# A change to a kernel

A Trainium2 kernel in Tile for eight cores. Each change is traced through the code before it is run; then its result is given, and at the end why.

## The reference

~~~python
import numpy as np
import jax
import jax.numpy as jnp
def _softmax(x, axis=-1):
    return jax.nn.softmax(x, axis=axis)
def _gelu(x):
    return jax.nn.gelu(x, approximate=True)
def _silu(x):
    return jax.nn.silu(x)
def _sigmoid(x):
    return jax.nn.sigmoid(x)
def _layernorm(x, axis=-1, eps=1e-05):
    m = jnp.mean(x, axis=axis, keepdims=True)
    v = jnp.var(x, axis=axis, keepdims=True)
    return (x - m) / jnp.sqrt(v + eps)
def _scatter_add(tgt, idx, src, axis=0):
    return tgt.at[idx].add(src)
def _segment_sum(src, seg, n):
    return jax.ops.segment_sum(src, seg, n)
kernel_name = 'mk_cond_resid_d2_seqx_r2_f672d7'
def setup_float32(seed: int=0):
    np.random.seed(seed)
    _w = jnp.asarray
    def _rec_inputs():
        import jax
        import jax.numpy as jnp
        _rk = jax.random.key(0)
        x = -0.000125 + 0.9999 * jax.random.normal(jax.random.fold_in(_rk, 1), (16, 512, 512), jnp.float32)
        _lenS = 512 - jax.random.randint(jax.random.fold_in(_rk, 7), (16,), 0, max(1, 512 // 4) + 1, jnp.int32)
        _lenS2 = 512 - jax.random.randint(jax.random.fold_in(_rk, 8), (16,), 0, max(1, 512 // 4) + 1, jnp.int32)
        cond_1024 = -0.00493535 + 1.00056 * jax.random.normal(jax.random.fold_in(_rk, 11), (16, 512), jnp.float32)
        return (x, cond_1024)
    x, cond_1024 = _rec_inputs()
    def _L0_cond_setup():
        import jax, jax.numpy as jnp
        import numpy as np
        import math
        N, T, D, H = (64, 256, 512, 512)
        key = jax.random.key(0)
        k1, k2, k3, k4 = jax.random.split(key, 4)
        x = jax.random.normal(k1, (N, T, D), dtype=jnp.float32)
        h0 = jax.random.normal(k2, (N, H), dtype=jnp.float32)
        Wx = jax.random.normal(k3, (D, 4 * H), dtype=jnp.float32) / math.sqrt(D)
        Wh = jax.random.normal(k4, (H, 4 * H), dtype=jnp.float32) / math.sqrt(H)
        b = jnp.zeros((4 * H,), dtype=jnp.float32)
        return {'x': x, 'h0': h0, 'Wx': Wx, 'Wh': Wh, 'b': b}
    _L0_cond_all = _L0_cond_setup()
    _L0_cond_in = {k: v for k, v in _L0_cond_all.items() if k in ('Wx', 'Wh', 'b')}
    del _L0_cond_all
    def _L1_cond_setup():
        import jax, jax.numpy as jnp
        import numpy as np
        N, T, D, H = (128, 256, 512, 512)
        key = jax.random.key(0)
        k1, k2, k3, k4 = jax.random.split(key, 4)
        x = jax.random.normal(k1, (N, T, D), dtype=jnp.float32)
        h0 = jax.random.normal(k2, (N, H), dtype=jnp.float32)
        Wx = jax.random.normal(k3, (D, H), dtype=jnp.float32) / np.sqrt(D)
        Wh = jax.random.normal(k4, (H, H), dtype=jnp.float32) / np.sqrt(H)
        b = jnp.zeros((H,), dtype=jnp.float32)
        return {'x': x, 'h0': h0, 'Wx': Wx, 'Wh': Wh, 'b': b}
    _L1_cond_all = _L1_cond_setup()
    _L1_cond_in = {k: v for k, v in _L1_cond_all.items() if k in ('Wx', 'Wh', 'b')}
    del _L1_cond_all
    return {'x': x, 'cond_1024': cond_1024, 'L0_cond_Wx': _L0_cond_in['Wx'], 'L0_cond_Wh': _L0_cond_in['Wh'], 'L0_cond_b': _L0_cond_in['b'], 'L1_cond_Wx': _L1_cond_in['Wx'], 'L1_cond_Wh': _L1_cond_in['Wh'], 'L1_cond_b': _L1_cond_in['b']}
def reference_float32(x, cond_1024, L0_cond_Wx, L0_cond_Wh, L0_cond_b, L1_cond_Wx, L1_cond_Wh, L1_cond_b):
    import jax
    import jax.numpy as jnp
    def _L0_cond_ref(x, h0, Wx, Wh, b):
        import jax, jax.numpy as jnp
        import numpy as np
        import math
        N, T, D, H = (64, 256, 512, 512)
        Hdim = h0.shape[1]
        c0 = jnp.zeros_like(h0)
        xW = jnp.einsum('ntd,dk->tnk', x, Wx) + b
        def step(carry, xw_t):
            prev_h, prev_c = carry
            a = xw_t + prev_h @ Wh
            i = jax.nn.sigmoid(a[:, :Hdim])
            f = jax.nn.sigmoid(a[:, Hdim:2 * Hdim])
            o = jax.nn.sigmoid(a[:, 2 * Hdim:3 * Hdim])
            g = jnp.tanh(a[:, 3 * Hdim:])
            next_c = f * prev_c + i * g
            next_h = o * jnp.tanh(next_c)
            return ((next_h, next_c), next_h)
        _, hs = jax.lax.scan(step, (h0, c0), xW)
        return jnp.transpose(hs, (1, 0, 2))
    def _L1_cond_ref(x, h0, Wx, Wh, b):
        import jax, jax.numpy as jnp
        import numpy as np
        N, T, D, H = (128, 256, 512, 512)
        xW = jnp.einsum('ntd,dh->tnh', x, Wx) + b
        def step(h, xw_t):
            h_next = jnp.tanh(h @ Wh + xw_t)
            return (h_next, h_next)
        _, hs = jax.lax.scan(step, h0, xW)
        return jnp.swapaxes(hs, 0, 1)
    x = x + _L0_cond_ref(x, cond_1024, L0_cond_Wx, L0_cond_Wh, L0_cond_b)
    x = x + _L1_cond_ref(x, cond_1024, L1_cond_Wx, L1_cond_Wh, L1_cond_b)
    return x
_drawn_inputs = setup_float32
def setup_float32(seed=0):
    import zlib
    import numpy as np
    out = dict(_drawn_inputs(seed))
    spreads = {'L0_cond_b': (0.0, 0.1), 'L1_cond_b': (0.0, 0.1)}
    factors = {}
    for name, (base, spread) in spreads.items():
        noise = np.random.default_rng([zlib.crc32(name.encode()), seed]).standard_normal(out[name].shape)
        drawn = base * np.exp(spread * noise) if base else spread * noise
        out[name] = jnp.asarray(drawn.astype(out[name].dtype))
    for name, factor in factors.items():
        out[name] = (out[name] * factor).astype(out[name].dtype)
    return out
def setup_inputs():
    return {k: jnp.asarray(v).astype(jnp.bfloat16) for k, v in setup_float32(0).items()}
def reference(**inputs):
    out = reference_float32(**{k: v.astype(jnp.float32) for k, v in inputs.items()})
    return jax.tree.map(lambda v: v.astype(jnp.bfloat16), out)
~~~

## The kernel

This version passes the check below. Lines that stand in the diff are not repeated here, as marked.

~~~python
# ... lines 1 to 41 stand in the diff
        "cond_1024": (("core_b", "hbm"), None),
    }
class Streams:
    def __init__(self, tc, tag, engines):
        self.engines = engines
# ... lines 47 to 179 stand in the diff
            bank = B[m]
            free = {"g": ("Ag", j, t - 1), "f": ("Ao", j, t - 1), "o": ("Af", j, t)}[ty]
# ... lines 182 to 188 stand in the diff
            for n, g in enumerate(gates):
                c = COL[g] + j * 128
                d = ((t - lo) * 2 + SLOT[g] % 2) * NB
                fin_mm = last and n == len(gates) - 1
                end = fin_mm and t == hi - 1 and ty != "f"
                l0.add("pe", ("P" + ty, j, t), [("H", k, t - 1), free], lambda d=d, c=c, end=end: pe.matmul(
                    bank[:, d:d + NB], Wh0[:, k, c:c + 128], hid(t - 1, k), start=False, stop=end, skip_group_check=True), signal=fin_mm)
        def l0_ew(kind, j, t):
            p, q = t % 2, (t + 1) % 2
            gi = GI[j][p][:]
            by3 = gi.rearrange("p (d b three) -> p d b three", d=2, three=3)
            C3 = Ct[j][p][:].rearrange("p (b three) -> p b three", three=3)[:, :, 2]
            Cp = Ct[j][q][:].rearrange("p (b three) -> p b three", three=3)[:, :, 2]
            F, O, TT = FO[j][p][:, 0:NB], FO[j][p][:, NB:2 * NB], Tt[j][p]
# ... lines 203 to 211 stand in the diff
                l0.add("act", (kind, j, t), [("Po", j, t)], lambda: act.activation(O, B[4 + j][:, df + NB:df + 2 * NB], AF.Sigmoid))
            elif kind == "T":
                l0.add("act", (kind, j, t), [("S", j, t)], lambda: act.activation(TT[:], C3, AF.Tanh, scale=0.5))
            elif kind == "M":
                l0.add("dve", (kind, j, t), [("Af", j, t), ("S", j, t - 1)], lambda: dve.tensor_tensor(by3[:, 1, :, 2], F, Cp, ALU.mult))
            elif kind == "S":
                l0.add("dve", (kind, j, t), [("M", j, t), ("Ag", j, t)], lambda: dve.tensor_tensor_scan(
# ... lines 219 to 317 stand in the diff
~~~

## The check

Each version is built for the chip and then run in the instruction-level simulator with its race detector on. The run must end, and the outputs must be finite and agree with the reference within bounds. A version can fail by a data race, a semaphore race, a deadlock, NaN or inf, wrong values, a read of memory that it has not written, or a refusal by the build. The simulator fills memory that was never written with NaN and refuses most reads of bytes that still belong to an earlier tile. Tile gives a tile its slot at its first write; tiles of one tag take their slots in the order in which the code first writes them, while other ready work may be reordered; a deadlock over slots is found when the kernel is built.

## Change 1, to the kernel above

~~~diff
--- before.py
+++ after.py
@@ -1,41 +1,47 @@
 import concourse.bass as bass
 import concourse.tile as tile
 from concourse import mybir
-from concourse.kernels.custom_comms.mesh import tile_mesh_allgather_device
+from concourse.kernels.custom_comms.operand import get_peer_info
+from concourse.libnrt import ArmIdentity
+from concourse.masks import make_identity
 AF = mybir.ActivationFunctionType
 ALU = mybir.AluOpType
 BF = mybir.dt.bfloat16
 F32 = mybir.dt.float32
-GROUPS = [list(range(8))]
 NB = 4
 T = 512
-TB = 64
-NBLK = T // TB
-LAG = 2
+XB = 32
+NXB = T // XB
+GROUPS = [32] * 14 + [16] * 3 + [8, 4, 4]
+START = [sum(GROUPS[:i]) for i in range(len(GROUPS))]
+NG = len(GROUPS)
+NSB = 4
+XCHUNKS = [(1, 4), (4, 8), (8, 12), (12, 16)]
 ORDER = [
-    ("g", 2, 0, 0), ("g", 2, 3, 0), ("f", 2, 0, 0), ("g", 2, 2, 0), ("f", 2, 2, 0), ("f", 2, 3, 0), ("f", 0, 2, 0),
-    ("f", 0, 1, 0), ("f", 0, 0, 0), ("g", 0, 2, 0), ("g", 0, 0, 0), ("f", 3, 2, 0), ("g", 3, 0, 0), ("g", 3, 2, 0),
-    ("f", 0, 3, 0), ("f", 1, 2, 0), ("f", 1, 0, 0), ("f", 3, 0, 0), ("g", 1, 2, 0), ("g", 1, 0, 0), ("f", 3, 1, 0),
-    ("f", 1, 3, 0), ("g", 1, 3, 0), ("f", 3, 3, 0), ("g", 3, 3, 0), ("f", 1, 1, 0), ("f", 2, 1, 0), ("g", 0, 3, 0),
-    ("o", 1, 2, 0), ("o", 0, 2, 0), ("o", 3, 2, 0), ("o", 2, 2, 0), ("o", 1, 0, 0), ("g", 3, 1, 0), ("g", 1, 1, 0),
-    ("g", 0, 1, 0), ("g", 2, 1, 0), ("o", 2, 0, 0), ("o", 0, 0, 0), ("o", 3, 0, 0), ("o", 3, 1, 0), ("o", 0, 3, 0),
-    ("o", 2, 3, 0), ("o", 3, 3, 0), ("o", 2, 1, 0), ("o", 1, 1, 0), ("o", 1, 3, 0), ("o", 0, 1, 0),
+    ("g", 1, 1, 0), ("f", 1, 0, 0), ("g", 1, 0, 0), ("g", 1, 3, 0), ("f", 1, 1, 0), ("f", 1, 3, 0), ("f", 0, 0, 0),
+    ("g", 0, 0, 0), ("f", 0, 1, 0), ("g", 0, 1, 0), ("f", 0, 2, 0), ("f", 3, 1, 0), ("g", 3, 1, 0), ("g", 3, 0, 0),
+    ("f", 3, 3, 0), ("f", 3, 0, 0), ("f", 2, 1, 0), ("f", 1, 2, 0), ("f", 2, 0, 0), ("g", 2, 1, 0), ("f", 3, 2, 0),
+    ("g", 2, 0, 0), ("g", 3, 3, 0), ("f", 0, 3, 0), ("g", 2, 3, 0), ("f", 2, 3, 0), ("f", 2, 2, 0), ("g", 0, 3, 0),
+    ("o", 0, 1, 0), ("o", 1, 1, 0), ("o", 2, 1, 0), ("o", 3, 1, 0), ("o", 0, 0, 0), ("g", 1, 2, 0), ("g", 3, 2, 0),
+    ("g", 0, 2, 0), ("g", 2, 2, 0), ("o", 2, 0, 0), ("o", 1, 0, 0), ("o", 3, 0, 0), ("o", 1, 2, 0), ("o", 3, 2, 0),
+    ("o", 1, 3, 0), ("o", 3, 3, 0), ("o", 0, 3, 0), ("o", 2, 3, 0), ("o", 0, 2, 0), ("o", 2, 2, 0),
 ]
 SELF_LAST = [
-    1, 0, 1, 1,
+    1, 1, 0, 1,
 ]
 ACT_ORDER = [
-    ("Ao", 1, -1), ("T", 1, -1), ("Af", 2, 0), ("Af", 0, 0), ("Ag", 2, 0), ("Ag", 0, 0), ("Af", 3, 0),
-    ("Af", 1, 0), ("Ag", 3, 0), ("Ao", 2, 0), ("T", 2, 0), ("T", 0, 0), ("Ag", 1, 0), ("Ao", 0, 0),
+    ("Ao", 2, -1), ("T", 2, -1), ("Af", 1, 0), ("Af", 0, 0), ("Ag", 1, 0), ("Ag", 0, 0), ("Af", 3, 0),
+    ("Af", 2, 0), ("Ag", 3, 0), ("Ao", 1, 0), ("T", 1, 0), ("T", 0, 0), ("Ag", 2, 0), ("Ao", 0, 0),
     ("T", 3, 0), ("Ao", 3, 0),
 ]
 DVE_ORDER = [
-    ("H", 3, -1), ("H", 1, -1), ("M", 2, 0), ("M", 0, 0), ("S", 2, 0), ("S", 0, 0), ("M", 3, 0),
-    ("M", 1, 0), ("S", 3, 0), ("H", 2, 0), ("S", 1, 0), ("H", 0, 0),
+    ("H", 3, -1), ("H", 2, -1), ("M", 1, 0), ("M", 0, 0), ("S", 1, 0), ("S", 0, 0), ("M", 3, 0),
+    ("M", 2, 0), ("S", 3, 0), ("H", 1, 0), ("S", 2, 0), ("H", 0, 0),
 ]
 SLOT = {"g": 0, "i": 1, "f": 2, "o": 3}
 RG = 16
 COL = {"i": 0, "f": 512, "o": 1024, "g": 1536}
+ARMS = 128
 def input_shard_spec():
     return {
         "x": (("core_b", "hbm"), None, None),
@@ -47,133 +53,143 @@
         self.sem = {e: tc.alloc_semaphore(f"{tag}_{e}") for e in engines}
         self.count = {e: 0 for e in engines}
         self.pos = {}
-        self.seen = {e: {o: 0 for o in engines} for e in engines}
         self.ops = {e: [] for e in engines}
     def add(self, e, key, waits, fn, signal=True, own_last=False):
         if signal:
             self.count[e] += 1
-            self.pos[key] = (e, self.count[e])
+            self.pos[key] = (self.sem[e], self.count[e])
         self.ops[e].append((waits, fn, signal, own_last))
     def emit(self, e):
         eng = self.engines[e]
+        seen = {}
         for waits, fn, signal, own_last in self.ops[e]:
             need = {}
             for key in waits:
-                if key in self.pos:
-                    o, n = self.pos[key]
-                    if n > self.seen[e][o]:
-                        need[o] = max(need.get(o, 0), n)
-            for o, n in need.items():
-                self.seen[e][o] = n
-            items = sorted(need.items(), key=lambda it: (it[0] != e) != own_last)
-            for o, n in items[:-1]:
-                eng.wait_ge(self.sem[o], n)
+                sem, n = key[1:] if key[0] == "ext" else self.pos.get(key, (None, 0))
+                if n > seen.get(id(sem), 0):
+                    need[id(sem)] = (sem, max(n, need.get(id(sem), (sem, 0))[1]))
+            items = sorted(need.values(), key=lambda it: (it[0] is not self.sem[e]) != own_last)
+            for sem, n in items:
+                seen[id(sem)] = n
+            for sem, n in items[:-1]:
+                eng.wait_ge(sem, n)
             ins = fn()
             if items:
-                o, n = items[-1]
-                ins.wait_op(self.sem[o], n, "sem-ge")
+                ins.wait_op(items[-1][0], items[-1][1], "sem-ge")
             if signal:
                 ins.then_inc(self.sem[e], 1)
-        self.ops[e] = []
 def kernel(tc, ins, outs):
     nc = tc.nc
-    pe, act, dve = nc.tensor, nc.scalar, nc.vector
+    pe, act, dve, pool, sp = nc.tensor, nc.scalar, nc.vector, nc.gpsimd, nc.sync
     out = outs[0]
     pid = nc.partition_id()
-    with tc.sbuf_pool(name="sb", bufs=1) as sb, tc.psum_pool(name="ps", bufs=1) as ps:
+    with tc.sbuf_pool(name="sb", bufs=1) as sb, tc.psum_pool(name="ps", bufs=1) as ps, \
+            tc.tile_pool(name="dram", bufs=1, space=bass.MemoryType.DRAM) as dr:
         Wh0 = sb.tile([128, 4, 2048], BF, name="Wh0")
+        Wx0 = sb.tile([128, 4, 2048], BF, name="Wx0")
         Wh1 = sb.tile([128, 4, 512], BF, name="Wh1")
         Wx1 = sb.tile([128, 4, 512], BF, name="Wx1")
         ident = sb.tile([128, 128], BF, name="ident")
         ones = sb.tile([128, 128], BF, name="ones")
         b1m = sb.tile([128, 512], BF, name="b1m")
+        b0r = sb.tile([16, 128], BF, name="b0r")
+        b0f = sb.tile([128, 16], F32, name="b0f")
+        c0r = sb.tile([NB, 512], BF, name="c0r")
         c0T = sb.tile([128, 4, NB], BF, name="c0T")
-        xT = sb.tile([128, 4, NB, T], BF, name="xT")
+        xs0 = sb.tile([128, 512], BF, name="xs0")
+        xs = sb.tile([128, NXB, 512], BF, name="xs")
+        xT0 = sb.tile([128, 4, NB, XB], BF, name="xT0")
+        xT = sb.tile([128, NXB, 4, NB, XB], BF, name="xT")
         xW = sb.tile([128, T, 4, 16], BF, name="xW")
-        mine = [sb.tile([128, TB * 16], BF, name=f"mine{i}") for i in range(3)]
-        recv = [sb.tile([128, 8, TB * 16], BF, name=f"recv{i}") for i in range(2)]
-        hin = [sb.tile([128, TB * 16], BF, name=f"hin{i}") for i in range(3)]
-        x1 = sb.tile([128, TB, 16], BF, name="x1")
-        h1 = [sb.tile([128, TB, 16], BF, name=f"h1_{i}") for i in range(2)]
-        y = sb.tile([128, 4, NB, TB], BF, name="y")
+        Ht = sb.tile([128, T * 16], BF, name="Ht")
+        x1 = [sb.tile([128, 32, 16], BF, name=f"x1_{i}") for i in range(2)]
+        h1 = [sb.tile([128, 32, 16], BF, name=f"h1_{i}") for i in range(2)]
+        y = [sb.tile([128, 4, NB, 32], BF, name=f"y_{i}") for i in range(2)]
+        yt = [sb.tile([4 * n, 512], BF, name=f"yt{g}") for g, n in enumerate(GROUPS)]
+        gath = [dr.tile([3, 4 * n, 512], BF, name=f"gath{g}") if g < NG - NSB else sb.tile([4 * n, 3, 512], BF, name=f"gath{g}")
+                for g, n in enumerate(GROUPS)]
         GI = [[sb.tile([128, 24], F32, name=f"GI{j}{p}") for p in range(2)] for j in range(4)]
         FO = [[sb.tile([128, 2 * NB], F32, name=f"FO{j}{p}") for p in range(2)] for j in range(4)]
         Ct = [[sb.tile([128, 12], F32, name=f"C{j}{p}") for p in range(2)] for j in range(4)]
         Tt = [[sb.tile([128, NB], F32, name=f"T{j}{p}") for p in range(2)] for j in range(4)]
         B = [ps.tile([128, 512], F32, name=f"B{i}") for i in range(8)]
-        from concourse.masks import make_identity
+        for b in range(NB):
+            act.dma_start(out=xs0[b * XB:(b + 1) * XB, :], in_=ins["x"][b, 0:XB, :])
+        Wx_v = ins["L0_cond_Wx"][:, :].rearrange("(k p) c -> p k c", p=128)
+        Wh_v = ins["L0_cond_Wh"][:, :].rearrange("(k p) c -> p k c", p=128)
+        for q in range(4):
+            sp.dma_start(out=Wx0[:, q, :], in_=Wx_v[:, q, :])
+        act.dma_start(out=b0r[:], in_=ins["L0_cond_b"][:].rearrange("(m p) -> m p", p=128))
+        act.dma_start(out=c0r[:], in_=ins["cond_1024"][:, :])
+        for q in range(4):
+            sp.dma_start(out=Wh0[:, q, :], in_=Wh_v[:, q, :])
         make_identity(nc, ident[:])
-        nc.gpsimd.memset(ones[:], 1.0)
-        nc.gpsimd.memset(b1m[:], 0.0)
-        for m in mine:
-            nc.gpsimd.memset(m[:], 0.0)
         for j in range(4):
             for p in range(2):
-                nc.gpsimd.memset(Ct[j][p][:], 0.0)
-                nc.gpsimd.memset(GI[j][p][:], 0.0)
-                nc.gpsimd.memset(GI[j][p][:].rearrange("p (d b three) -> p d b three", d=2, three=3)[:, 0, :, 1], 1.0)
-                nc.gpsimd.memset(GI[j][p][:].rearrange("p (d b three) -> p d b three", d=2, three=3)[:, 1, :, 0], 1.0)
-        with tc.sbuf_pool(name="setup", bufs=1) as su:
-            xs = su.tile([128, 4, NB, 512], BF, name="xs")
-            Wx0 = su.tile([128, 4, 2048], BF, name="Wx0")
-            b0 = su.tile([128, 16], BF, name="b0")
-            b0f = su.tile([128, 16], F32, name="b0f")
-            for q in range(4):
-                eng = nc.sync if q % 2 == 0 else nc.scalar
-                eng.dma_start(out=xs[:, q, :, :], in_=ins["x"][:, q * 128:(q + 1) * 128, :].rearrange("b p d -> p b d"))
-            nc.sync.dma_start(out=Wx0[:], in_=ins["L0_cond_Wx"][:, :].rearrange("(k p) c -> p k c", p=128))
-            nc.scalar.dma_start(out=Wh0[:], in_=ins["L0_cond_Wh"][:, :].rearrange("(k p) c -> p k c", p=128))
-            nc.sync.dma_start(out=Wh1[:], in_=ins["L1_cond_Wh"][:, :].rearrange("(k p) c -> p k c", p=128))
-            nc.scalar.dma_start(out=Wx1[:], in_=ins["L1_cond_Wx"][:, :].rearrange("(k p) c -> p k c", p=128))
-            nc.sync.dma_start(out=b1m[0:1, :], in_=ins["L1_cond_b"][:].unsqueeze(0))
-            with nc.allow_non_contiguous_dma("small transposed loads"):
-                nc.sync.dma_start(out=b0[:], in_=ins["L0_cond_b"][:].rearrange("(m p) -> p m", p=128))
-                for b in range(NB):
-                    nc.scalar.dma_start(out=c0T[:, :, b], in_=ins["cond_1024"][b, :].rearrange("(k p) -> p k", p=128))
-            dve.tensor_copy(b0f[:], b0[:])
-            dve.tensor_scalar_mul(b0f[:, 0:4], b0f[:, 0:4], 0.5)
-            nc.gpsimd.tensor_scalar_mul(Wx0[:, :, 0:512], Wx0[:, :, 0:512], 0.5)
-            nc.gpsimd.tensor_scalar_mul(Wh0[:, :, 0:512], Wh0[:, :, 0:512], 0.5)
-            nbank = 0
-            for q in range(4):
-                for b in range(NB):
-                    ptile = B[nbank % 8]
-                    for k in range(4):
-                        pe.matmul(ptile[:, k * 128:(k + 1) * 128], xs[:, q, b, k * 128:(k + 1) * 128], ident[:], start=True, stop=True)
-                    dst = xT[:, :, b, q * 128:(q + 1) * 128]
-                    src = ptile[:].rearrange("p (k t) -> p k t", k=4)
-                    if nbank % 2 == 0:
-                        dve.tensor_copy(dst, src)
-                    else:
-                        act.copy(dst, src)
-                    nbank += 1
-            for q in range(4):
-                for gi, g in enumerate("ifog"):
-                    for j in range(4):
-                        ptile = B[nbank % 8]
-                        c = COL[g] + j * 128
-                        for k in range(4):
-                            pe.matmul(ptile[:], Wx0[:, k, c:c + 128], xT[:, k, :, q * 128:(q + 1) * 128], start=(k == 0), stop=(k == 3))
-                        s = SLOT[g] * NB
-                        dst = xW[:, q * 128:(q + 1) * 128, j, s:s + NB].rearrange("p t b -> p b t")
-                        src = ptile[:].rearrange("p (b t) -> p b t", b=NB)
-                        bias = b0f[:, gi * 4 + j:gi * 4 + j + 1]
-                        if nbank % 2 == 0:
-                            dve.tensor_scalar_add(dst, src, bias)
-                        else:
-                            act.activation(dst, src, AF.Identity, bias=bias)
-                        nbank += 1
+                dve.memset(Ct[j][p][:], 0.0)
+                dve.memset(GI[j][p][:], 0.0)
+                dve.memset(GI[j][p][:].rearrange("p (d b three) -> p d b three", d=2, three=3)[:, 0, :, 1], 1.0)
+                dve.memset(GI[j][p][:].rearrange("p (d b three) -> p d b three", d=2, three=3)[:, 1, :, 0], 1.0)
+        pool.memset(ones[:], 1.0)
+        pool.memset(b1m[:], 0.0)
+        for g in range(NG):
+            pool.memset(yt[g][:], 0.0)
+            if g >= NG - NSB:
+                pool.memset(gath[g][:], 0.0)
+        pe.matmul(B[6][:, 0:16], b0r[:], ident[0:16, 0:16], start=True, stop=True)
+        dve.tensor_copy(b0f[:], B[6][:, 0:16])
+        dve.tensor_scalar_mul(b0f[:, 0:4], b0f[:, 0:4], 0.5)
+        for k in range(4):
+            pe.matmul(B[5][:, k * NB:(k + 1) * NB], c0r[:, k * 128:(k + 1) * 128], ident[0:NB, 0:NB], start=True, stop=True)
+        dve.tensor_copy(c0T[:], B[5][:, 0:16].rearrange("p (k b) -> p k b", k=4))
+        for k in range(4):
+            pe.matmul(B[4][:, k * 128:(k + 1) * 128], xs0[:, k * 128:(k + 1) * 128], ident[:], start=True, stop=True)
+        dve.tensor_copy(xT0[:].rearrange("p k b t -> p (k b t)"), B[4][:])
+        def project(src, j, n):
+            g = "ifog"[n // 4]
+            k = n % 4
+            c = COL[g] + j * 128
+            return pe.matmul(B[j][:, n // 4 * 128:(n // 4 + 1) * 128], Wx0[:, k, c:c + 128],
+                             src[:, k, :, :].rearrange("p b t -> p (b t)"), start=(k == 0), stop=(k == 3))
+        def evacuate(eng, blk, j, gi):
+            g = "ifog"[gi]
+            dst = xW[:, blk * XB:(blk + 1) * XB, j, SLOT[g] * NB:(SLOT[g] + 1) * NB].rearrange("p t b -> p b t")
+            src = B[j][:, gi * 128:(gi + 1) * 128].rearrange("p (b t) -> p b t", b=NB)
+            bias = b0f[:, gi * 4 + j:gi * 4 + j + 1]
+            half = 0.5 if g == "i" else 1.0
+            if eng is act:
+                return act.activation(dst, src, AF.Identity, bias=bias, scale=half)
+            return dve.tensor_scalar(dst, src, half, bias, ALU.mult, ALU.add)
+        for j in range(4):
+            for n in range(16):
+                project(xT0, j, n)
+            for gi in range(4):
+                evacuate(act if j % 2 == 0 else dve, 0, j, gi)
+        for k in range(4):
+            dve.tensor_scalar_mul(Wh0[:, k, 0:512], Wh0[:, k, 0:512], 0.5)
         l0 = Streams(tc, "l0", {"pe": pe, "act": act, "dve": dve})
         l1 = Streams(tc, "l1", {"pe": pe, "act": act, "dve": dve})
         fin = tc.alloc_semaphore("fin")
+        outsem = tc.alloc_semaphore("outsem")
+        sent = tc.alloc_semaphore("sent")
+        xsem = [tc.alloc_semaphore(f"xsem{i}") for i in range(len(XCHUNKS))]
+        wsem = tc.alloc_semaphore("wsem")
+        xwsem = [None] + [tc.alloc_semaphore(f"xwsem{i}") for i in range(1, NXB)]
+        hsem = [tc.alloc_semaphore(f"hsem{g}") for g in range(NG)]
+        gsem = [tc.alloc_semaphore(f"gsem{g}") for g in range(NG)]
+        at = {}
+        for k in range(ARMS):
+            arm = ArmIdentity(k, n=ARMS)
+            at[arm.logical] = arm.pa
+        PAIR, GATHER = 8, 16
         def hid(t, k):
             if t < 0:
                 return c0T[:, k, :]
-            blk, tt = divmod(t, TB)
-            return mine[blk % 3][:, tt * 16 + k * NB:tt * 16 + (k + 1) * NB]
+            return Ht[:, t * 16 + k * NB:t * 16 + (k + 1) * NB]
         def group(m, t):
             lo = t - (t - 2 * m) % RG
             return max(lo, 0), min(lo + RG, T)
+        left = {}
         def l0_pe(ty, k, j, t):
             m = j if ty == "g" else 4 + j
             lo, hi = group(m, t)
@@ -182,7 +198,8 @@
             left[(ty, j, t)] = left.get((ty, j, t), 0) + 1
             if left[(ty, j, t)] == 1 and t == lo and ty != "o":
                 s0 = 0 if ty == "g" else 2 * NB
-                l0.add("pe", ("A", m, t), [free], lambda: pe.matmul(
+                arrived = [("ext", xwsem[blk], PAIR) for blk in range(lo // XB, (hi - 1) // XB + 1) if blk > 0]
+                l0.add("pe", ("A", m, t), [free] + arrived, lambda: pe.matmul(
                     bank[:, 0:(hi - lo) * 2 * NB], ident[:], xW[:, lo:hi, j, s0:s0 + 2 * NB], start=True, stop=False, skip_group_check=True), signal=False)
             last = left[(ty, j, t)] == 4
             gates = {"g": "gi", "f": "f", "o": "o"}[ty]
@@ -203,9 +220,9 @@
             dg = (t - group(j, t)[0]) * 2 * NB
             df = (t - group(4 + j, t)[0]) * 2 * NB
             if kind == "Ag":
-                for_out = bass.AP(gi.tensor, gi.offset + 2, [gi.ap[0], [11, 2], [3, NB]])
+                dst = bass.AP(gi.tensor, gi.offset + 2, [gi.ap[0], [11, 2], [3, NB]])
                 l0.add("act", (kind, j, t), [("Pg", j, t)], lambda: act.activation(
-                    for_out, B[j][:, dg:dg + 2 * NB].rearrange("p (d b) -> p d b", d=2), AF.Tanh))
+                    dst, B[j][:, dg:dg + 2 * NB].rearrange("p (d b) -> p d b", d=2), AF.Tanh))
             elif kind == "Af":
                 l0.add("act", (kind, j, t), [("Pf", j, t)], lambda: act.activation(F, B[4 + j][:, df:df + NB], AF.Sigmoid))
             elif kind == "Ao":
@@ -219,99 +236,144 @@
                     Ct[j][p][:], gi[:, 0:12], gi[:, 12:24], 0.0, ALU.mult, ALU.add), own_last=bool(SELF_LAST[j]))
             elif kind == "H":
                 l0.add("dve", (kind, j, t), [("T", j, t), ("Ao", j, t)], lambda: dve.tensor_tensor(hid(t, j), O, TT[:], ALU.mult))
-        left = {}
-        def plan_l0(t0):
-            for n in range(t0 - 1, t0 + TB + 2):
-                for ty, k, j, off in ORDER:
-                    if t0 <= n + off < t0 + TB:
-                        l0_pe(ty, k, j, n + off)
-                for kind, j, off in ACT_ORDER:
-                    if t0 <= n + off < t0 + TB:
-                        l0_ew(kind, j, n + off)
-                for kind, j, off in DVE_ORDER:
-                    if t0 <= n + off < t0 + TB:
-                        l0_ew(kind, j, n + off)
-        G = 32
+        for n in range(-2, T + 2):
+            for ty, k, j, off in ORDER:
+                if 0 <= n + off < T:
+                    l0_pe(ty, k, j, n + off)
+            for kind, j, off in ACT_ORDER + DVE_ORDER:
+                if 0 <= n + off < T:
+                    l0_ew(kind, j, n + off)
+        for blk in range(NXB):
+            ch = next((i for i, (lo, hi) in enumerate(XCHUNKS) if lo <= blk < hi), None)
+            if ch is None:
+                l1.add("act", ("tc", 0), [], lambda: act.copy(
+                    xT[:, 0].rearrange("p k b t -> p (k b t)"), xT0[:].rearrange("p k b t -> p (k b t)")))
+                continue
+            bank = B[4 + blk % 2]
+            for k in range(4):
+                l1.add("pe", ("tp", blk), [("ext", xsem[ch], 64), ("tc", blk - 2)], lambda bank=bank, k=k, blk=blk: pe.matmul(
+                    bank[:, k * 128:(k + 1) * 128], xs[:, blk, k * 128:(k + 1) * 128], ident[:], start=True, stop=True), signal=(k == 3))
+            l1.add("dve", ("tc", blk), [("tp", blk)], lambda bank=bank, blk=blk: dve.tensor_copy(
+                xT[:, blk].rearrange("p k b t -> p (k b t)"), bank[:]))
+            for j in range(4):
+                for n in range(16):
+                    l1.add("pe", ("pp", blk, j), [("tc", blk), ("ev", blk - 1, j)], lambda blk=blk, j=j, n=n: project(xT[:, blk], j, n),
+                           signal=(n == 15))
+                e = "act" if j % 2 == 0 else "dve"
+                for gi in range(4):
+                    l1.add(e, ("ev", blk, j), [("pp", blk, j)], lambda e=e, blk=blk, j=j, gi=gi: evacuate(act if e == "act" else dve, blk, j, gi),
+                           signal=(gi == 3))
         R = [B[0], B[1]]
         Y = [B[2], B[3]]
-        def plan_l1(blk, hsrc, dst):
-            t0 = blk * TB
-            hc, hp = h1[blk % 2], h1[(blk + 1) % 2]
-            l1.add("dve", ("x1", blk), [("Pp", blk - 1, TB // G - 1)], lambda: dve.tensor_tensor(
-                x1[:].rearrange("p t (k b) -> p t k b", k=4), hsrc[:].rearrange("p (t k b) -> p t k b", k=4, b=NB),
-                xT[:, :, :, t0:t0 + TB].rearrange("p k b t -> p t k b"), ALU.add))
-            for gi in range(TB // G):
-                gn = blk * (TB // G) + gi
-                bank = R[gn % 2]
+        for g, (t0, G) in enumerate(zip(START, GROUPS)):
+            blk, tb = divmod(t0, XB)
+            xg, hc, hp, yg, bank, Yb = x1[g % 2], h1[g % 2], h1[(g + 1) % 2], y[g % 2], R[g % 2], Y[g % 2]
+            hl = GROUPS[g - 1] - 1
+            l1.add("dve", ("x1", g), [("ext", hsem[g], PAIR), ("pr", g - 2), ("y", g - 2), ("tc", 0)],
+                   lambda xg=xg, blk=blk, tb=tb, t0=t0, G=G: dve.tensor_tensor(
+                       xg[:, 0:G, :].rearrange("p t (k b) -> p t k b", k=4),
+                       Ht[:, t0 * 16:(t0 + G) * 16].rearrange("p (t k b) -> p t k b", k=4, b=NB),
+                       xT[:, blk, :, :, tb:tb + G].rearrange("p k b t -> p t k b"), ALU.add))
+            o4 = [bank[:, 0:G * 16].rearrange("p (t c) -> p t c", c=16)[:, :, j * NB:(j + 1) * NB] for j in range(4)]
+            for j in range(4):
+                l1.add("pe", None, [("h", START[g - 1] - 1 if g > 0 else -1), ("ext", wsem, 48), ("ev", NXB - 1, 2), ("ev", NXB - 1, 3)],
+                       lambda o=o4[j], j=j, G=G: pe.matmul(
+                           o, b1m[:, j * 128:(j + 1) * 128], ones[:, 0:G * NB].rearrange("p (t b) -> p t b", b=NB),
+                           start=(j == 0), stop=False, skip_group_check=True), signal=False)
+            for j in range(4):
+                for k in range(4):
+                    l1.add("pe", ("pr", g), [("x1", g)], lambda o=o4[j], j=j, k=k, xg=xg, G=G: pe.matmul(
+                        o, Wx1[:, k, j * 128:(j + 1) * 128], xg[:, 0:G, k * NB:(k + 1) * NB],
+                        start=False, stop=False, skip_group_check=True), signal=(j == 3 and k == 3))
+            for tl in range(G):
+                t = t0 + tl
                 for j in range(4):
-                    o4 = bank[:].rearrange("p (t c) -> p t c", c=16)[:, :, j * NB:(j + 1) * NB]
-                    l1.add("pe", None, [("h", (gn - 1) * G - 1)], lambda o4=o4, j=j: pe.matmul(
-                        o4, b1m[:, j * 128:(j + 1) * 128], ones[:, 0:128].rearrange("p (t b) -> p t b", b=NB),
-                        start=(j == 0), stop=False, skip_group_check=True), signal=False)
-                for j in range(4):
-                    o4 = bank[:].rearrange("p (t c) -> p t c", c=16)[:, :, j * NB:(j + 1) * NB]
                     for k in range(4):
-                        l1.add("pe", ("Pp", blk, gi), [("x1", blk)], lambda o4=o4, j=j, k=k, gi=gi: pe.matmul(
-                            o4, Wx1[:, k, j * 128:(j + 1) * 128], x1[:, gi * G:(gi + 1) * G, k * NB:(k + 1) * NB],
-                            start=False, stop=False, skip_group_check=True), signal=(j == 3 and k == 3))
-                for tt in range(G):
-                    tl = gi * G + tt
-                    t = t0 + tl
-                    for j in range(4):
-                        for k in range(4):
-                            def mm(j=j, k=k, tt=tt, tl=tl, t=t, bank=bank):
-                                if t == 0:
-                                    rhs = c0T[:, k, :]
-                                elif tl == 0:
-                                    rhs = hp[:, TB - 1, k * NB:(k + 1) * NB]
-                                else:
-                                    rhs = hc[:, tl - 1, k * NB:(k + 1) * NB]
-                                return pe.matmul(bank[:, tt * 16 + j * NB:tt * 16 + (j + 1) * NB], Wh1[:, k, j * 128:(j + 1) * 128], rhs,
-                                                 start=False, stop=(tt == G - 1 and j == 3 and k == 3), skip_group_check=True)
-                            l1.add("pe", ("r", t), [("h", t - 1)], mm, signal=(j == 3 and k == 3))
-                    l1.add("act", ("h", t), [("r", t)], lambda tt=tt, tl=tl, bank=bank: act.activation(hc[:, tl, :], bank[:, tt * 16:(tt + 1) * 16], AF.Tanh))
-            l1.add("dve", ("y", blk), [("h", t0 + TB - 1), ("tr", blk - 1, 3, 1)], lambda: dve.tensor_tensor(
-                y[:].rearrange("p k b t -> p t k b"), x1[:].rearrange("p t (k b) -> p t k b", k=4),
-                hc[:].rearrange("p t (k b) -> p t k b", k=4), ALU.add))
-            for m in range(2):
-                for k in range(4):
-                    l1.add("pe", ("tr", blk, k, m), [("y", blk), ("cp", blk - 1, m)], lambda m=m, k=k: pe.matmul(
-                        Y[m][:, k * 128:(k + 1) * 128], y[:, k, 2 * m:2 * m + 2, :].rearrange("p b t -> p (b t)"), ident[:],
-                        start=True, stop=True, skip_group_check=True), signal=(k == 3))
-                l1.add("dve", ("cp", blk, m), [("tr", blk, 3, m)], lambda m=m: dve.tensor_copy(
-                    dst[:].rearrange("p (m c) -> p m c", m=2)[:, m, :], Y[m][:]))
-        tiles0 = [Wh0, ident, xW] + B
+                        def mm(j=j, k=k, tl=tl, t=t, G=G, bank=bank, hc=hc, hp=hp, hl=hl):
+                            if t == 0:
+                                rhs = c0T[:, k, :]
+                            elif tl == 0:
+                                rhs = hp[:, hl, k * NB:(k + 1) * NB]
+                            else:
+                                rhs = hc[:, tl - 1, k * NB:(k + 1) * NB]
+                            return pe.matmul(bank[:, tl * 16 + j * NB:tl * 16 + (j + 1) * NB], Wh1[:, k, j * 128:(j + 1) * 128], rhs,
+                                             start=False, stop=(tl == G - 1 and j == 3 and k == 3), skip_group_check=True)
+                        l1.add("pe", ("r", t), [("h", t - 1)], mm, signal=(j == 3 and k == 3))
+                l1.add("act", ("h", t), [("r", t), ("y", g - 2)], lambda tl=tl, bank=bank, hc=hc: act.activation(
+                    hc[:, tl, :], bank[:, tl * 16:(tl + 1) * 16], AF.Tanh))
+            l1.add("dve", ("y", g), [("h", t0 + G - 1), ("tr", g - 2)], lambda yg=yg, xg=xg, hc=hc, G=G: dve.tensor_tensor(
+                yg[:].rearrange("p k b t -> p k (b t)")[:, :, 0:NB * G].rearrange("p k (b t) -> p t k b", b=NB),
+                xg[:, 0:G, :].rearrange("p t (k b) -> p t k b", k=4),
+                hc[:, 0:G, :].rearrange("p t (k b) -> p t k b", k=4), ALU.add))
+            for k in range(4):
+                l1.add("pe", ("tr", g), [("y", g), ("cp", g - 2)], lambda yg=yg, k=k, G=G, Yb=Yb: pe.matmul(
+                    Yb[0:NB * G, k * 128:(k + 1) * 128], yg[:, k].rearrange("p b t -> p (b t)")[:, 0:NB * G], ident[:],
+                    start=True, stop=True, skip_group_check=True), signal=(k == 3))
+            l1.add("dve", ("cp", g), [("tr", g)], lambda g=g, G=G, Yb=Yb: dve.tensor_copy(yt[g][:], Yb[0:NB * G, :]))
+        rest = [Wh0, Wx0, Wh1, Wx1, ident, ones, b1m, b0f, c0T, xs, xT0, xT, xW, Ht] + x1 + h1 + y + B
         for j in range(4):
             for p in range(2):
-                tiles0 += [GI[j][p], FO[j][p], Ct[j][p], Tt[j][p]]
-        tiles1 = [Wh1, Wx1, ident, ones, b1m, xT, x1, y] + B[0:4]
-        for s in range(NBLK + LAG):
-            has0 = s < NBLK
-            blk1 = s - LAG
-            tiles = [mine[s % 3]]
-            if has0:
-                plan_l0(s * TB)
-                tiles += tiles0 + [mine[(s - 1) % 3] if s > 0 else c0T]
-            if blk1 >= 0:
-                plan_l1(blk1, hin[blk1 % 3], mine[s % 3])
-                tiles += [a for a in tiles1 if all(a is not o for o in tiles)]
-                tiles += [hin[blk1 % 3], h1[blk1 % 2]] + ([h1[(blk1 + 1) % 2]] if blk1 > 0 else [c0T])
-            with tc.tile_critical(done={(fin, 3): tiles}):
-                for name, eng in (("pe", pe), ("act", act), ("dve", dve)):
-                    if has0:
-                        with eng.If(pid >= 4):
-                            l0.emit(name)
-                    if blk1 >= 0:
-                        with eng.If(pid < 4):
-                            l1.emit(name)
-                    eng.drain().then_inc(fin, 1)
-            tile_mesh_allgather_device(
-                tc, recv[s % 2][:], mine[s % 3][:], "R p f -> S p R f", replica_groups=GROUPS)
-            if has0:
-                nc.sync.dma_start(out=hin[s % 3][:].unsqueeze(1), in_=recv[s % 2][:, bass.ds((pid + 4) % 8, 1), :])
-            if blk1 >= 0:
-                src = recv[s % 2][:].rearrange("p r (m d) -> p r m d", m=2)
-                for bb in range(2):
-                    for r in range(4):
-                        dsto = out[4 * r:4 * r + 4, blk1 * TB:(blk1 + 1) * TB, :].rearrange("(m bb) t d -> bb t m d", bb=2)[bb]
-                        (nc.sync if r % 2 == 0 else nc.gpsimd).dma_start(out=dsto, in_=src[bb * 64:(bb + 1) * 64, r])
+                rest += [GI[j][p], FO[j][p], Ct[j][p], Tt[j][p]]
+        done = {(fin, 5): rest}
+        for g in range(NG):
+            done[(outsem, g + 1)] = [yt[g], gath[g]]
+        with tc.tile_critical(done=done):
+            for name, eng in (("pe", pe), ("act", act), ("dve", dve)):
+                with eng.If(pid >= 4):
+                    l0.emit(name)
+                with eng.If(pid < 4):
+                    l1.emit(name)
+                eng.drain().then_inc(fin, 1)
+            for i, (lo, hi) in enumerate(XCHUNKS):
+                for b in range(NB):
+                    sp.dma_start(out=xs[b * XB:(b + 1) * XB, lo:hi, :],
+                                 in_=ins["x"][b, lo * XB:hi * XB, :].rearrange("(n t) d -> t n d", t=XB)).then_inc(xsem[i], 16)
+                if i == 0:
+                    sp.dma_start(out=Wx1[:], in_=ins["L1_cond_Wx"][:, :].rearrange("(k p) c -> p k c", p=128)).then_inc(wsem, 16)
+                    sp.dma_start(out=Wh1[:], in_=ins["L1_cond_Wh"][:, :].rearrange("(k p) c -> p k c", p=128)).then_inc(wsem, 16)
+                    sp.dma_start(out=b1m[0:1, :], in_=ins["L1_cond_b"][:].unsqueeze(0)).then_inc(wsem, 16)
+            for s, n in [(q, 64) for q in xsem] + [(wsem, 48)]:
+                sp.wait_ge(s, n)
+            sp.drain().then_inc(fin, 1)
+            for arm in pool.switch_core_id(n=ARMS):
+                rank = arm.logical % 8
+                chip = arm.logical - rank
+                def send(dst, src, sem, to, engines):
+                    peer = get_peer_info(arm.pa, at[chip + to])
+                    mask = peer.peer_dma_mask
+                    assert mask.bit_count() == engines, (arm, to, hex(mask))
+                    pool.remote_dma(dst, src, remote_sem=sem, local_sem=sent, pid=peer.peer_pid,
+                                    routing_id=peer.peer_routing_id, dma_engine_mask=mask)
+                    return engines
+                total = 0
+                if rank >= 4:
+                    for g, (t0, G) in enumerate(zip(START, GROUPS)):
+                        pool.wait_ge(l0.sem["dve"], max(l0.pos[("H", k, t0 + G - 1)][1] for k in range(4)))
+                        sl = Ht[:, t0 * 16:(t0 + G) * 16]
+                        total += send(sl, sl, hsem[g], rank - 4, PAIR)
+                    pool.sem_inc(outsem, NG)
+                else:
+                    for blk in range(1, NXB):
+                        pool.wait_ge(l1.sem["act"], l1.pos[("ev", blk, 2)][1])
+                        pool.wait_ge(l1.sem["dve"], l1.pos[("ev", blk, 3)][1])
+                        sl = xW[:, blk * XB:(blk + 1) * XB].rearrange("p t j c -> p (t j c)")
+                        total += send(sl, sl, xwsem[blk], rank + 4, PAIR)
+                    for g in range(NG):
+                        pool.wait_ge(l1.sem["dve"], l1.pos[("cp", g)][1])
+                        if rank == 0:
+                            pool.wait_ge(gsem[g], 3 * GATHER)
+                        else:
+                            dst = gath[g][rank - 1] if g < NG - NSB else gath[g][:, rank - 1]
+                            total += send(dst, yt[g][:], gsem[g], 0, GATHER)
+                        pool.sem_inc(outsem, 1)
+                if total:
+                    pool.wait_ge(sent, total)
+            pool.drain().then_inc(fin, 1)
+        for g, (t0, G) in enumerate(zip(START, GROUPS)):
+            for b in range(NB):
+                sp.dma_start(out=out[b, t0:t0 + G, :], in_=yt[g][b * G:(b + 1) * G, :])
+            if g < NG - NSB:
+                sp.dma_start(out=out[4:16, t0:t0 + G, :], in_=gath[g][:].rearrange("r (b t) d -> (r b) t d", b=NB))
+            else:
+                for b in range(NB):
+                    sp.dma_start(out=out[4:16, t0:t0 + G, :].rearrange("(r b) t d -> b t r d", b=NB)[b], in_=gath[g][b * G:(b + 1) * G])
~~~

### Trace

1. Diff, hunk by hunk.
- Header: `GROUPS` becomes 20 time groups, `XB`=32, 16 x blocks, `XCHUNKS`, new `ORDER`/`ACT_ORDER`/`DVE_ORDER`/`SELF_LAST`, `ARMS`.
- `Streams`: `pos` holds the semaphore itself; `("ext", sem, n)` waits appear; `seen` becomes local to `emit`.
- Setup: the allgather buffers go; `xs0`, `xT0`, `Wx0`, whole-sequence `Ht`, `yt[g]`, `gath[g]` (16 in DRAM, 4 in SBUF) come. Block 0 is projected everywhere, through banks 4, 5, 6 and 0-3.
- Layer 0: `xwsem` waits on the seed matmul; one plan over all T.
- Layer 1: ranks 0-3 also project blocks 1-15, then run 20 groups in banks 0-3.
- Tail: one critical section, `pool.remote_dma` traffic, output DMAs on `sp`.

2. Constants. 14·32 + 3·16 + 8 + 4 + 4 = 512, so `NG`=20. Starts include 0, 448, 464, 480, 496, 504, 508. `divmod(508, 32)` gives block 15, tb 28, and 28+4=32. No group crosses a block.

3. Space, per partition: `xW` 65536, `Wh0`/`Wx0` 32768, `xs`/`xT`/`Ht` 49152, `yt` 20480, SBUF `gath` 4·3072=12288, `Wh1`/`Wx1` 8192, the rest about 12.6 KB. About 201000 bytes against roughly 212992 usable; small-tile padding does not consume the 11 KB left.

4. `Streams`. Does `self.pos.get(key, (None, 0))` lose a needed wait? Planning finishes before `emit`, so only keys that never exist give 0, such as `("h",-1)`, `("tc",-1)`, `("ev",0,j)`. For the last, Tile itself tracks the block 0 evacuations, which precede the critical section. External waits use the same max and `seen` logic.

5. Setup values. `b0r` [16,128] against `ident[0:16,0:16]` gives [128,16]; columns 0-3 are halved and `evacuate` scales the i product by 0.5, so 0.5·(xW+b) stands. ScalarE computes func(scale·in+bias), the same form as the DVE line. `project` opens a group with start in a bank whose earlier columns are finished. On the accumulate flags, the Trainium skill's PSUM page says a start clears bits, not data, so finished columns survive. `Wh0` i columns are halved once.

6. Layer 0 deadlock under the new orders. Of the 28 PE entries before the first o, 16 are all f products and 12 are g for j=1, 0, 3. `("o",0,1)` needs Af(1,t), second to none after ACT's Ao(2,t-1), T(2,t-1). Then Af0, Ag1, Ag0, Af3, Af2, Ag3 all have PE inputs already issued. T1 and T0 need S1 and S0, which DVE reaches after M1 and M0. Ag2 needs `g` j=2, whose PE entries wait only for H, Ag(2,t-1) and, at the seed, `xwsem`. H(2,t) heads the next DVE step and needs Ao(2,t), which heads ACT's next step. No cycle, at t=0 or later. At t=511 the loop to `T + 2` supplies the -1 entries.

7. Layer 0 banks. An o write in bank 4+j waits Af(j,t); the next f and its seed wait Ao(j,t-1). Seeds at lo wait `xwsem[blk]` for every block from lo//32 to (hi-1)//32, so a 16-step window spanning steps 24-39 waits for block 1; block 0 is local.

8. Projection on ranks 0-3. Block 1: `tp` waits `xsem[0]`≥64, which is four DMAs of 16, all of them. It writes bank 5; `tc` copies; `pp` waits `tc` and `ev` of the prior block; `ev` waits `pp`. Block 15 uses bank 5 after `tc(13)`. Banks 0/2 are read by ACT, 1/3 by DVE, each rewritten only after `ev`. Does `tp(2)` need a wait for bank 4's old reader? That was setup, closed by critical entry.

9. Layer 1 banks. The group 0 bias waits `ev(15,2)` on ACT and `ev(15,3)` on DVE; both engines are FIFO and ev(15,0), ev(15,1) precede, so banks 0-3 are free. Group 2's bias waits `h(31)`, group 0's last bank 0 read. Start falls on j=0 only, which clears the bank; the other j columns find clear bits and overwrite, then accumulate. `r(t)` waits `h(t-1)`, so PE and ACT never meet in one bank. `tr(g)` waits `cp(g-2)`.

10. Layer 1 buffers. `x1(g)` waits `pr(g-2)` and `y(g-2)`. Does `x1(1)` read `xT[1]`, written by the same DVE, unsynchronised? `ev(1,1)` on DVE waited `pp(1,1)`, which waited `tc(1)`, so the order exists through PE. `h` waits `y(g-2)` before reusing `h1`; the PE read of the old last column precedes via r. `y` waits `tr(g-2)`. For G=4, `y` packs 16 columns and `tr` produces 16 partitions.

11. Remote traffic. `xW` sends wait ACT's ev(blk,2) and DVE's ev(blk,3), hence all four j. The receiver writes only block 0 locally, so the destinations are disjoint. `Ht` sends wait the latest H of t0+G-1. One transfer feeds each `hsem`/`xwsem`, and the wait is its full engine count 8; the DMA page of the Trainium skill requires exactly the full count. `gsem` waits 48 = 3·16, all three senders. `sent` is waited only at its total, 440 on ranks 1-3. Ranks 0-3 send xW before waiting for `cp`, so neither half blocks the other. Whether each mask has 8 or 16 bits is asserted; `get_peer_info` is not printed.

12. Finish. `fin` gets pe, act, dve, sp, pool: five, as `done` asks. `outsem` reaches g+1 only after `cp(g)` and, on rank 0, `gsem[g]`. The output DMAs read what those release. `gath` rows r then b give batches 4-15 in order, both in DRAM form and in the SBUF form `b t r d`.

13. Who writes `gath` on ranks 1-7? SBUF copies get the Pool memset; `yt` too. The 16 DRAM copies are unwritten there, yet `sp` copies them to that core's `out`. Does this fail? Only rank 0 assembles results: ranks 4-7 deliberately write zeros from `yt`. The design is coherent only if rank 0's output is judged, and that selection is not printed. A DRAM-to-DRAM copy computes nothing on the bytes, but the unwritten-read rule could still catch it.

14. Rank 0's Pool memset of SBUF `gath` has no semaphore path to rank 1's later write. The send comes after some five hundred recurrence steps, so values are likely safe; a cross-core detector could object.

15. Forecast. Local synchronisation, bank reuse, counts and layouts close. The riskiest access in the data path is the remote `Ht` write read by `x1`, closed by `("ext", hsem[g], PAIR)`. The remaining doubt is steps 13 and 14, with the unwritten DRAM `gath` first. A pass is the likelier outcome.

Verdict before the run: it passes the check (chance of passing: 66 in 100).

### Result

The version produced NaN or inf.

~~~text
concourse.bass_interp.WorkerFailure: Worker process crashed during simulation: 2 (exit code 1)
Worker 2 raised bass_rust.NonfiniteError: gath0_152 has 196608 nan elements, 100%
~~~

## Trying a fix

Step 13 of the trace found it: `gath0` holds 3·128·512 = 196608 elements, the message's count, and on worker 2 no line writes it before `sp` copies it to `out`. The repair writes zeros to every `gath[g]` on cores 1 to 7. Core 0 is left out because of step 14, and the SBUF memset moves with it.

~~~diff
--- before.py
+++ after.py
@@ -106,4 +106,5 @@
         h1 = [sb.tile([128, 32, 16], BF, name=f"h1_{i}") for i in range(2)]
         y = [sb.tile([128, 4, NB, 32], BF, name=f"y_{i}") for i in range(2)]
+        zr = sb.tile([128, 3, 512], BF, name="zr")
         yt = [sb.tile([4 * n, 512], BF, name=f"yt{g}") for g, n in enumerate(GROUPS)]
         gath = [dr.tile([3, 4 * n, 512], BF, name=f"gath{g}") if g < NG - NSB else sb.tile([4 * n, 3, 512], BF, name=f"gath{g}")
@@ -135,6 +136,5 @@
         for g in range(NG):
             pool.memset(yt[g][:], 0.0)
-            if g >= NG - NSB:
-                pool.memset(gath[g][:], 0.0)
+        pool.memset(zr[:], 0.0)
         pe.matmul(B[6][:, 0:16], b0r[:], ident[0:16, 0:16], start=True, stop=True)
         dve.tensor_copy(b0f[:], B[6][:, 0:16])
@@ -175,4 +175,5 @@
         xsem = [tc.alloc_semaphore(f"xsem{i}") for i in range(len(XCHUNKS))]
         wsem = tc.alloc_semaphore("wsem")
+        zsem = tc.alloc_semaphore("zsem")
         xwsem = [None] + [tc.alloc_semaphore(f"xwsem{i}") for i in range(1, NXB)]
         hsem = [tc.alloc_semaphore(f"hsem{g}") for g in range(NG)]
@@ -311,5 +312,5 @@
                     start=True, stop=True, skip_group_check=True), signal=(k == 3))
             l1.add("dve", ("cp", g), [("tr", g)], lambda g=g, G=G, Yb=Yb: dve.tensor_copy(yt[g][:], Yb[0:NB * G, :]))
-        rest = [Wh0, Wx0, Wh1, Wx1, ident, ones, b1m, b0f, c0T, xs, xT0, xT, xW, Ht] + x1 + h1 + y + B
+        rest = [Wh0, Wx0, Wh1, Wx1, ident, ones, b1m, b0f, c0T, xs, xT0, xT, xW, Ht, zr] + x1 + h1 + y + B
         for j in range(4):
             for p in range(2):
@@ -333,4 +334,8 @@
                     sp.dma_start(out=Wh1[:], in_=ins["L1_cond_Wh"][:, :].rearrange("(k p) c -> p k c", p=128)).then_inc(wsem, 16)
                     sp.dma_start(out=b1m[0:1, :], in_=ins["L1_cond_b"][:].unsqueeze(0)).then_inc(wsem, 16)
+            with sp.If(pid >= 1):
+                for g, n in enumerate(GROUPS):
+                    zdst = gath[g][:].rearrange("r p d -> p r d") if g < NG - NSB else gath[g][:]
+                    sp.dma_start(out=zdst, in_=zr[0:4 * n, :, :]).then_inc(zsem, 16)
             for s, n in [(q, 64) for q in xsem] + [(wsem, 48)]:
                 sp.wait_ge(s, n)
@@ -352,4 +357,5 @@
                         sl = Ht[:, t0 * 16:(t0 + G) * 16]
                         total += send(sl, sl, hsem[g], rank - 4, PAIR)
+                    pool.wait_ge(zsem, 16 * NG)
                     pool.sem_inc(outsem, NG)
                 else:
@@ -359,4 +365,6 @@
                         sl = xW[:, blk * XB:(blk + 1) * XB].rearrange("p t j c -> p (t j c)")
                         total += send(sl, sl, xwsem[blk], rank + 4, PAIR)
+                    if rank > 0:
+                        pool.wait_ge(zsem, 16 * NG)
                     for g in range(NG):
                         pool.wait_ge(l1.sem["dve"], l1.pos[("cp", g)][1])
~~~

Twenty DMAs of 16 bring `zsem` to 320 on cores 1 to 7, and Pool waits for all of it before any `outsem` increment, so the copies to `out` read zeros there. Core 0 receives all three rows from cores 1 to 3. `zr` adds 3072 bytes a partition to about 201000, inside the usable space. The new `sp.If` and faults that the early stop hid, such as a race over remote writes, remain the risk. Chance of passing: 66 in 100.

The patched version passed the check.

The run confirms that nothing unwritten is read any more and that `sp.If(pid >= 1)` builds; the patched version was not run on a chip. It mainly quiets the check: seven cores now copy zeros into rows that they never compute. One wait for 320 covers all groups, so on ranks 1 to 3 even the first gather send waits for the last zero DMA. Taking the SBUF memset off core 0 was not tested alone and is not proven necessary.

## Why change 1 failed

The deciding rule is the check's: memory never written holds NaN, and a plain copy that reads it as bfloat16 fails a version, on any core. Before the change, `tile_mesh_allgather_device` ran on all eight cores and filled `recv` on each before the copies to `out`. The gather now goes to rank 0 alone, while the copies still run everywhere, released outside rank 0 without any `gsem` wait.

On a chip only the checker objects: ranks 1 to 7 would copy leftover bytes into rows that rank 0 alone fills properly.

The trace in hindsight. Step 13 found the place, then turned to which core's output is judged, and step 15 forecast a pass. It left open whether a plain copy of unwritten bytes on an unjudged core might go unchecked. The check's statement demands finite outputs and names reads of unwritten memory as failures, with no exception for a core or for DMA.

Step 14's doubt, rank 0's setup memset of SBUF `gath` against remote writes, was not what stopped this run. The patched version lacks that memset and writes no zeros to `gath` on rank 0, so its pass does not settle the doubt.

Step 6 says `H(2,t)` heads the next DVE step; `("H", 3, -1)` heads it and H of 2 follows. That opens no cycle. Step 12 says that `outsem` reaches g+1 only after `cp(g)`; on ranks 4 to 7 `pool.sem_inc(outsem, NG)` raises it after the `Ht` sends, with no `cp` at all, so there it shows nothing about `gath`. The space sum, the 440 and the 16/4 split of `gath` recount correctly.

To carry over. When a gather moves to one core but the code that reads its buffer still runs on all, list the writer of that buffer on every core. Such an unwritten read on a core whose output is unused still fails this check.
